# A change to a kernel

A Trainium2 kernel in raw Bass. Each change is traced through the code before it is run; then its result is given, and at the end why.

## The kernel

This version passes the check below. Parts that the changes do not touch are left out, as marked.

~~~python
import concourse.bass as bass
from concourse import mybir
from contextlib import ExitStack
F32 = mybir.dt.float32
F32R = mybir.dt.float32r
BF16 = mybir.dt.bfloat16
FP16 = mybir.dt.float16
I8 = mybir.dt.int8
ALU = mybir.AluOpType
ACT = mybir.ActivationFunctionType
AX = mybir.AxisListType.X
P = 128
B = 8
S = 512
D = 512
T = S // P
C = D // P
H = 16
DH = D // H
HG = P // DH
G = 77
HID = 2048
# ... lines 23 to 27 left out
def f32(ap):
    return ap.bitcast(F32)
class Steps:
    def __init__(self, sem, turn, per, base=0):
        self.sem, self.turn, self.per, self.base, self.done = sem, turn, per, base, 0
    def inc(self, instruction):
        self.done += 1
        instruction.then_inc(self.sem, 1)
    def after(self, k):
        return self.turn * self.per + (self.base + k)
    def join(self, eng):
        eng.wait_ge(self.sem, self.after(self.done))
    def end(self):
        assert self.done == self.per, (self.done, self.per)
def start_at_one(eng, *sems):
    for sem in sems:
# ... lines 44 to 46 left out
        self.nc, self.name, self.stack, self.sems = nc, name, ExitStack(), []
# ... lines 48 to 55 left out
    def sb(self, name, shape, dt=F32):
        return self.stack.enter_context(self.nc.sbuf_tensor(f"{self.name}_{name}", shape, dt))
    def ps(self, name, shape):
        return self.stack.enter_context(self.nc.psum_tensor(f"{self.name}_{name}", shape, F32))
    def sem(self, name):
        self.sems.append(self.nc.alloc_semaphore(f"{self.name}_{name}"))
        return self.sems[-1]
# ... lines 63 to 66 left out
def split3(nc, out, lhs, rhs, ks):
    terms = [(0, 0), (0, 1), (1, 0)]
    for i, k in enumerate(ks):
        for j, (a, b) in enumerate(terms):
            last = nc.tensor.matmul(out, lhs(a, k), rhs(b, k), start=(i == 0 and j == 0),
                                    stop=(i == len(ks) - 1 and j == len(terms) - 1))
    return last
def make_identity(pool, ident, sem):
    pool.memset(ident, 0.0).then_inc(sem, 1)
    pool.wait_ge(sem, 1)
    pool.affine_select(out=ident, in_=ident, compare_op=ALU.not_equal, fill=1.0, base=0,
                       pattern=[[-1, P]], channel_multiplier=1).then_inc(sem, 1)
class Weights:
    def __init__(self, ps, names, stages):
        self.names, self.stages = names, stages
        self.loaded = [ps.sem(f"w_loaded{i}") for i in range(2)]
        self.hi_done, self.lo_done = ps.sem("w_hi"), ps.sem("w_lo")
    def load(self, eng):
        for i, (dram, _, _) in enumerate(self.names):
            if i >= 2:
                eng.wait_ge(self.lo_done, i - 1)
            eng.dma_start(self.stages[i % 2], kxn(dram)).then_inc(self.loaded[i % 2], 16)
    def hi(self, act):
        for i, (_, hi, _) in enumerate(self.names):
            act.wait_ge(self.loaded[i % 2], 16 * (i // 2 + 1))
            act.activation(hi, self.stages[i % 2], ACT.Copy).then_inc(self.hi_done, 1)
    def lo(self, dve):
        for i, (_, hi, lo) in enumerate(self.names):
            dve.wait_ge(self.hi_done, i + 1)
# ... lines 96 to 102 stand in the diff
    SLOTS = 6
    HALF = N // 2
# ... lines 105 to 107 left out
    ORDER = [("rq", 0), ("rk", 0), ("rq", 1), ("rk", 1), ("e", 0), ("rq", 2), ("rk", 2), ("e", 1), ("e", 2),
             ("rq", 3), ("rk", 3), ("e", 3), ("rq", 4), ("rk", 4), ("e", 4), ("e", 5), ("k", 0), ("k", 1),
# ... lines 110 to 116 stand in the diff
        BV = ps.sb("bv", [P, D])
        X = ps.sb("x", [P, NT, D])
# ... lines 119 to 130 stand in the diff
        undo = ps.sb("undo", [P, 2])
        x_ps = [ps.ps(f"x{i}", [P, C, P]) for i in range(2)]
        bank = [ps.ps(f"bank{i}", [P, 512]) for i in range(RING)]
        TERNARY = [SW[i][:].bitcast(BF16)[:, 0:C * HID] for i in range(2)]
        NAMES = ("lq", "lk", "k", "v", "next_k", "next_q")
        ln = LayerNorm(ps, XROW, XROW)
        shift = ps.sb("shift", [P, T])
        s_row, s_rown, s_frow, s_rows, s_norm = (ps.sem(n) for n in ("row", "rown", "frow", "rows", "norm"))
# ... lines 139 to 150 stand in the diff
        def width(t):
            return min(P, N - t * P)
        def columns(t):
            return slice(t * P, t * P + width(t))
        def masked_of(t):
            return [i for i, (u, _) in enumerate(MASKED) if u == t]
        def chunk(i):
            return slice(CHUNK * i, CHUNK * i + CHUNK)
        def quarter(i):
            return SW[1][:, chunk(i)].rearrange("p (k n) -> p k n", k=C)
        stage = {"lq": quarter(0), "lk": quarter(1), "k": quarter(2), "v": XROW[:], "next_k": FROW[:],
                 "next_q": RQS[:, 0:C, :]}
        def step(name):
            return NAMES.index(name) + 1
# ... lines 165 to 167 left out
        def _(sp):
# ... lines 169 to 188 left out
            values = v1_s.rearrange("b g d -> (b g) d")
# ... lines 190 to 197 left out
            def first(a):
# ... lines 199 to 208 left out
            sp.dma_start(stage["next_q"], kxn(next_wq)).then_inc(s_w["next_q"], 16)
            sp.wait_ge(s_sign, 4)
            sp.dma_start(t1_s, TERNARY[0]).then_inc(s_store, 16)
            for t in range(NT):
                store_values(t)
# ... lines 214 to 224 stand in the diff
        def _(pool):
            make_identity(pool, ident[:], s_ident)
            for i in range(2):
                pool.memset(E[i][:], 0.0).then_inc(s_ident, 1)
            pool.memset(ones[:], 1.0).then_inc(s_ident, 1)
# ... lines 230 to 232 left out
        def _(pe):
# ... lines 234 to 248 left out
                    else:
                        pe.wait_ge(taken[kind], i + 1)
# ... lines 251 to 266 stand in the diff
                    for c in range(C):
# ... lines 268 to 285 left out
        def _(act):
# ... lines 287 to 292 stand in the diff
            def next_rows():
                act.wait_ge(s_rows, ROWS_N)
                for t in range(T):
                    act.activation(XROW[:, t, :], XROW[:, t, :], ACT.Identity, bias=shift[:, t:t + 1],
                                   scale=ln.rstd[:, t:t + 1]).then_inc(s_norm, 1)
            def free_of(name):
                if name == "v":
                    act.wait_ge(made["rq"], NT)
                elif name == "next_k":
                    act.wait_ge(made["rk"], NT)
                elif name == "next_q":
# ... lines 304 to 317 stand in the diff
            for kind, i in ORDER:
                src = out(kind, i)
                if kind == "rq":
                    act.wait_ge(made["rq"], i + 1)
# ... lines 322 to 350 left out
        def _(dve):
            def low(n):
                dve.wait_ge(s_hi, step(n))
                dve.tensor_tensor(W[n][1][:], stage[n], f32(W[n][0][:]), ALU.subtract).then_inc(s_lo, 1)
# ... lines 355 to 358 left out
            def mean(i):
# ... lines 360 to 363 left out
                me.inc(dve.tensor_scalar(wmean[:, i:i + 1], wmean[:, i:i + 1], 1.0 / (D * HID), 1e-5, ALU.mult, ALU.max))
                me.join(dve)
# ... lines 366 to 371 stand in the diff
                dve.tensor_scalar(T8[:, chunk(j)], SW[i][:, chunk(j)], wscale[:, i:i + 1], None,
                                  ALU.mult).then_inc(s_whole, 1)
            dve.wait_ge(s_ident, 2)
# ... lines 375 to 395 stand in the diff
                    ("e", 4): lambda: low("next_k"), ("e", 5): lambda: whole(0, 2), ("e", 6): lambda: whole(0, 3),
                    ("e", 7): lambda: sums(1, 0), ("v", 0): lambda: sums(1, 1), ("v", 1): lambda: sums(1, 2),
                    ("v", 2): lambda: sums(1, 3), ("v", 3): lambda: mean(1)}
            for kind, i in ORDER:
# ... lines 400 to 403 left out
                    dve.tensor_copy(RK[0:n, i, :], src[0:n, :]).then_inc(taken["rk"], 1)
# ... lines 405 to 407 left out
                elif kind == "e":
# ... lines 409 to 411 left out
                    for j in range(1, HG, 2):
                        rows = slice(DH * j, DH * j + DH)
                        dve.tensor_copy(E[i % 2][rows, :, j, :], src[rows, :].rearrange("p (c n) -> p c n", c=C)[:, :, DH * j:DH * j + DH]
# ... lines 415 to 425 stand in the diff
        self.X, self.XN = X, XN
        self.stats = ps.sb("ln_stats", [P, T, 6])
        self.mv = ps.sb("ln_mv", [P, T, 2])
        self.var = ps.sb("ln_var", [P, T])
        self.rstd = ps.sb("ln_rstd", [P, T])
# ... lines 431 to 441 left out
    def moments(self, dve, me):
        for t in range(T):
            self.statistics(dve, t, me)
        self.aggregate(dve, me)
    def statistics(self, dve, t, me):
        me.inc(dve.bn_stats(self.stats[:, t, :], self.X[:, t, :]))
    def aggregate(self, dve, me):
# ... lines 449 to 453 left out
        dve.tensor_scalar(self.var[:], self.mv[:, :, 1], EPS, None, ALU.add).then_inc(self.s_var, 1)
    def scale(self, dve, b, me):
        dve.wait_ge(self.s_rstd, b + 1)
# ... lines 457 to 463 stand in the diff
    AV = [("j", "av", -1, {AV_AT: (1, 3)}), ("m", 1, 4)]
    Q = [("j", "q", 3, {Q_AT: (1, 5)}), ("m", 1, 6)]
    SUM = [("j", "sum", -1, {}), ("m", 1, 7)]
    TAIL = [("j", "bs", -1, {}), ("j", "bo", -1, {}), ("j", "nm", 1, {}), ("m", 2, 0), ("j", "k", 3, {K_AT: (2, 1)})]
    def own(kind, c, ahead=0):
        return ("j", kind, c + ahead * C, {})
    ORDER = [
# ... lines 471 to 479 left out
    LAST_STEP = HEAD + AV + [("out", 0), ("s", 1), ("out", 1), ("s", 2)] + SUM + [("out", 2), ("s", 3), ("out", 3)] + TAIL
    RELATIVE = ("av", "q", "sum", "bs", "bo", "nm", "k")
    N_MAX = 2 * T
# ... lines 483 to 488 stand in the diff
    def here(turn):
        return turn if isinstance(turn, int) else MIDDLE
    def order(turn, i):
# ... lines 492 to 498 stand in the diff
            elif token[0] == "j":
                _, kind, rel, inner = token
                rel = i + rel if kind in RELATIVE else rel
                inner = {at: (i + n, m) for at, (n, m) in inner.items() if exists(i + n)}
                if exists(rel):
                    todo.append(("j", (kind, rel, turn), inner))
# ... lines 505 to 513 stand in the diff
                [token[1] for turn in range(B) for i in range(C) for token in order(turn, i) if token[0] == "j"] + LATE]
    def place(job):
        kind, rel, turn = job
# ... lines 517 to 529 stand in the diff
        FT = [ps.sb(f"ft{h}", [P, C, S], F32R) for h in "hl"]
# ... lines 531 to 533 left out
        KT = [[ps.sb(f"k{h}{i}", [P, S], F32R) for i in range(C)] for h in "hl"]
# ... lines 535 to 542 stand in the diff
        O = ps.sb("o", [P, T, P])
# ... lines 544 to 556 stand in the diff
        taken = {n: ps.sem(f"taken_{n}") for n in KINDS}
        high = {n: ps.sem(f"high_{n}") for n in ("x", "f", "e", "k")}
        s_sn, s_max, s_st, s_exp, s_pv, s_sum = (ps.sem(n) for n in ("sn", "max", "st", "exp", "pv", "sum"))
        s_nextw, s_nexto, s_nextx, s_nexthi, s_nextlo, s_x1, s_xadd, s_rows = (
            ps.sem(n) for n in ("nextw", "nexto", "nextx", "nexthi", "nextlo", "x1", "xadd", "rows"))
        s_bias, s_bohi, s_bolo, s_gate, s_tanh, s_undo, s_conv = (
            ps.sem(n) for n in ("bias", "bohi", "bolo", "gate", "tanh", "undo", "conv"))
        block = ps.block()
        def wait_some(eng, sem, value):
# ... lines 566 to 572 stand in the diff
            ahead()
# ... lines 574 to 585 left out
        def _(sp):
# ... lines 587 to 615 left out
            sp.sem_inc(s_x, 16)
# ... lines 617 to 636 stand in the diff
            for group in range(HT // HG):
# ... lines 638 to 654 left out
            sp.wait_ge(s_conv, 16 + HT * 16)
# ... lines 656 to 668 stand in the diff
            for i, row in enumerate((0, DH)):
                pool.memset(f32(lead.pick[row:row + 1, :]), 1.0).then_inc(s_ones, 1)
                pool.wait_ge(s_ones, 7 + i)
            def step(turn, i):
                n = turn * C + i
                if i == 3 and here(turn) < B - 2:
                    ln.pool_power(pool, turn + 2)
                pool.wait_ge(s_exp, n * T + 2)
                wait_some(pool, made["sum"], n)
                pool.tensor_tensor(ES[:], E[0][:], E[1][:], ALU.add).then_inc(s_sum, 1)
                for k in (2, 3):
                    pool.wait_ge(s_exp, n * T + k + 1)
                    pool.wait_ge(s_sum, n * 3 + k - 1)
                    pool.tensor_tensor(ES[:], ES[:], E[k][:], ALU.add).then_inc(s_sum, 1)
# ... lines 683 to 690 stand in the diff
                out = bank(task)
# ... lines 692 to 711 left out
                elif kind == "e":
                    pe.wait_ge(taken["q"], n + 1)
# ... lines 714 to 719 stand in the diff
                    pe.wait_ge(s_max, n * N_MAX + N_MAX)
# ... lines 721 to 737 left out
                else:
                    src, whole = {"bs": (ST, "sum"), "bo": (OT, "av")}[kind]
# ... lines 740 to 756 left out
            def for_maximum(turn, rel, m):
                n, c = turn * C + rel, rel % C
                if m == 0:
                    pe.wait_ge(taken["e"], n + 1)
                    pe.wait_ge(taken["k"], n + 1)
                wait_some(pe, s_max, n * N_MAX + m)
                for r in range(2):
                    own = heads(2 * (m % 2) + r)
                    last = pe.matmul(sn_ps[:, r, :], QT[0][c][own, m // 2 * P:m // 2 * P + P], KT[0][c][own, :],
                                     start=True, stop=True)
                last.then_inc(s_sn, 1)
# ... lines 768 to 783 left out
            def step(turn, i):
                for token in order(turn, i):
                    if token[0] == "out":
                        first_rows(token[1])
                    elif token[0] == "s":
                        scores(turn, i, token[1])
                    elif token[0] == "m":
                        for_maximum(turn, token[1], token[2])
                    elif token[0] == "j":
                        job(token[1], token[2])
# ... lines 794 to 810 stand in the diff
            clock(pe, step, ahead, late)
        @block.scalar
        def _(act):
            act.sem_inc(s_norm, T)
            def job(task):
# ... lines 816 to 838 left out
                elif kind == "av":
# ... lines 840 to 842 left out
                    act.activation(OT[:], src, ACT.Copy).then_inc(taken["av"], 1)
                else:
                    wait_some(act, made["bs"], n)
                    act.activation(ST[:], src, ACT.Copy).then_inc(taken["sum"], 1)
            def numerators(turn, i, k):
                n = turn * C + i
                act.wait_ge(s_st, n * T + k + 1)
                if here(turn) * C + i:
                    if k < T - 1:
                        act.wait_ge(s_pv, n * 3 - 2 + k)
                    else:
                        act.wait_ge(made["av"], n)
                    act.wait_ge(s_sum, n * 3 - 3 + max(k, 1))
                act.activation(E[k][:], st_ps[:], ACT.Exp, scale=SCALE).then_inc(s_exp, 1)
            def normalised(b, part):
                if part == 0:
                    act.wait_ge(s_dve, b * ROWS_N + ROWS_N)
                for t in (2 * part, 2 * part + 1):
                    act.activation(X[:, t, :], X[:, t, :], ACT.Identity, bias=shift[:, t:t + 1],
                                   scale=ln.rstd[:, t:t + 1]).then_inc(s_norm, 1)
            def step(turn, i):
                for token in order(turn, i):
                    if token[0] == "s":
                        numerators(turn, i, token[1])
                    elif token[0] == "norm":
                        normalised(turn + token[2], token[1])
                    elif token[0] == "j":
                        job(token[1])
# ... lines 871 to 885 stand in the diff
            def following(i):
# ... lines 887 to 896 left out
        def _(dve):
            dve.sem_inc(s_dve, ROWS_N)
            dve.sem_inc(ln.s_var, 1)
            def job(task):
# ... lines 901 to 928 left out
            def maximum(turn, rel, m):
                n, c = turn * C + rel, rel % C
                dve.wait_ge(s_sn, n * N_MAX + m + 1)
                if m == 0:
                    wait_some(dve, made["nm"], n - 1)
                dve.tensor_reduce(MX[c % 2][:, m // 2, 2 * DH * (m % 2):2 * DH * (m % 2) + DH + 1:DH], sn_ps[:], AX, ALU.max,
                                  negate=True).then_inc(s_max, 1)
# ... lines 936 to 950 left out
            rows0 = Steps(s_rows, 0, lead.ROWS_N)
# ... lines 952 to 960 left out
            def step(turn, i):
                for token in order(turn, i):
                    if token[0] == "out":
                        first_rows(token[1])
                    elif token[0] == "m":
                        maximum(turn, token[1], token[2])
                    elif token[0] == "j":
# ... lines 968 to 993 stand in the diff
            def late():
# ... lines 995 to 1021 left out
class Lead:
    ROWS_N = LayerNorm.DVE_N + 5 + T + 1
    def __init__(self, tile, Wo, bo, gx, g, undo_s, conv_w, conv_b):
        self.Wo, self.bo, self.gx, self.g, self.undo_s, self.conv_w, self.conv_b = Wo, bo, gx, g, undo_s, conv_w, conv_b
        self.pick = tile("pick", [P, P], F32R)
        self.BO = tile("out_bias", [P, D], F32R)
        self.TG, self.TGX, self.undo = (tile(n, [P, 2]) for n in ("gate", "gate_x", "undo_both"))
# ... lines 1029 to 1034 left out
    def quantised_rows(self, dve, XN, me, first_factors_read=None, rows_read=None):
# ... lines 1036 to 1048 left out
        last = pe.matmul(out[:, t * P:t * P + P], columns[:, t:t + 1].broadcast_to([P, P]), ident,
                         start=True, stop=True)
# ... lines 1051 to 1055 left out
        W1 = ps.sb("w1", [P, C, HID], BF16)
        W2 = ps.sb("w2", [P, HT, D], BF16)
        CW, CB, pick, BO, TG, TGX, undo = lead.CW, lead.CB, lead.pick, lead.BO, lead.TG, lead.TGX, lead.undo
        XQ, F1 = lead.XQ, lead.F1
        DG = ps.sb("dg", [P, HT * 3, DH])
        ident = ps.sb("ident", [P, P])
# ... lines 1062 to 1080 left out
        ln = LayerNorm(ps, X, XN)
        s_ident, s_undo2, s_w2, s_dg = (ps.sem(n) for n in ("ident", "undo2", "w2load", "dg"))
        s_w1 = [ps.sem(f"w1load{i}") for i in range(GROUPS)]
        s_x, s_o, s_store = ps.sem("x"), ps.sem("o"), ps.sem("store")
        s_ohi, s_olo, s_x1, s_xadd, s_rows, s_cols = (ps.sem(n) for n in ("ohi", "olo", "x1", "xadd", "rows", "cols"))
# ... lines 1086 to 1090 left out
        ROWS_N = lead.ROWS_N
# ... lines 1092 to 1306 left out
            def high(a):
                act.wait_ge(s_o, a * 16 + 16)
                act.activation(OH[:], f32(OL[:]), ACT.Copy).then_inc(s_ohi, 1)
# ... lines 1310 to 1536 left out
def context_attention_pass(nc, x2_s, g, bq, bo, k1_s, v1_s, x3_s, next_w, WQ, WO, X, XN, NEXT):
# ... lines 1538 to 1545 left out
    AHEAD = [("x", c, 0) for c in range(C)] + [("q", c, 0) for c in range(3)]
    LATE = [("att", 2, B - 1), ("att", 3, B - 1)] + [("out", t, B - 1) for t in range(T)]
    MIDDLE = 2
    def jobs_of(turn, c):
        here = MIDDLE if not isinstance(turn, int) else turn
# ... lines 1551 to 1554 left out
    SEQUENCE = AHEAD + [job for turn in range(B) for job in whole(turn)] + LATE
    def place(turn, job):
        kind, i, b = job
        if isinstance(b, int):
            return SEQUENCE.index(job), 0
        lag = next(d for group in TURN for k, n, d in group if (k, n) == (kind, i))
        return SEQUENCE.index((kind, i, MIDDLE + lag)), turn - MIDDLE
    def former(turn, job):
        at, shift = place(turn, job)
        if at < 2:
            return None
        kind, i, b = SEQUENCE[at - 2]
        return kind, i, shift + b
    with Pass(nc, "xat") as ps:
        W = {"q": WQ, "o": WO}
        ident = ps.sb("ident", [P, P])
        BQ = ps.sb("bq", [P, C])
        BO = ps.sb("bo", [P, D])
        TG = ps.sb("tg", [P, 2])
        XR = ps.sb("xr", [P, T, D])
        XT = [ps.sb(f"xt{h}", [P, C, S], F32R) for h in "hl"]
# ... lines 1576 to 1579 left out
        MX = [ps.sb(f"mx{i}", [P, HG, T]) for i in range(2)]
        SM = [ps.sb(f"sm{i}", [P, HG, T, G]) for i in range(2)]
        E = [ps.sb(f"e{i}", [P, HG * T, G]) for i in range(2)]
# ... lines 1583 to 1588 left out
        pj_ps = [ps.ps(f"pj{i}", [P, 512]) for i in range(2)]
        s_v4 = s_ps[:, :, 0:T * G].rearrange("p j (t g) -> p j t g", t=T)
        ln = LayerNorm(ps, X, XN)
        s_ident, s_cols, s_act0, s_pool = (ps.sem(n) for n in ("ident", "cols", "act0", "pool"))
        s_x, s_xr, s_v, s_store, s_dve = (ps.sem(n) for n in ("x", "xr", "v", "store", "dve"))
# ... lines 1594 to 1600 left out
        STAGE = ps.sb("stage", [P, C, D])
# ... lines 1602 to 1875 left out
            def normalise(b, part, first=False):
                me = Steps(s_dve, b, ln.DVE_N)
                if part == 0:
                    dve.wait_ge(s_x, b * 16 + 16)
                    ln.moments(dve, me)
                else:
                    me.done = 2 * T + 1
                    dve.wait_ge(made["x"], b * C)
                    ln.scale(dve, b, me)
# ... lines 1885 to 1921 left out
def recurrence_pass(nc, x3_s, gates, wo, uo, bo, in_c, xt_s, WO, YC, XT, WX, X, XN):
    with Pass(nc, "rec") as ps:
        WU = [[ps.sb(f"wu{n}{h}", [P, C, D], F32R) for h in "hl"] for n in range(3)]
        ident = ps.sb("ident", [P, P])
# ... lines 1926 to 1929 left out
        ones = ps.sb("ones", [2, 2])
        BO = ps.sb("bo", [P, D])
        XW = ps.sb("xw", [P, C, S])
        SW = ps.sb("sw", [P, C, D])
        C2 = ps.sb("c2", [P, C, S])
        CH = [ps.sb(f"c{h}", [P, C, S], F32R) for h in "hl"]
# ... lines 1936 to 1942 left out
        pj_ps = [ps.ps(f"pj{i}", [P, 512]) for i in range(2)]
        s_ident, s_cols, s_act0, s_dve0 = (ps.sem(n) for n in ("ident", "cols", "act0", "dve0"))
        ln = LayerNorm(ps, X, XN)
        s_wl = [ps.sem(f"wl{i}") for i in range(4)]
        s_whi, s_wlo = ps.sem("whi"), ps.sem("wlo")
        s_x, s_store, s_dve, s_pj, s_xw, s_hi, s_lo = (
            ps.sem(n) for n in ("x", "store", "dve", "pj", "xw", "hi", "lo"))
# ... lines 1950 to 1958 left out
        def load(eng, i):
            eng.dma_start(whole_stages[stage_of(i)], kxn(names[i][0])).then_inc(s_wl[stage_of(i)], 16)
# ... lines 1961 to 2004 left out
        def _(pe):
# ... lines 2006 to 2017 left out
            def gate_part(m, n, part, alone):
                W, R = ((WX, XT), (WU, CH))[part]
# ... lines 2020 to 2183 left out
def output_pass(nc, x3_s, xt_s, g, WO, YC, XT7, out):
    RING = 3
    ORDER = [B - 1] + list(range(B - 1))
    with Pass(nc, "out") as ps:
        TG = ps.sb("tg", [P, 2])
        X = [ps.sb(f"x{i}", [P, T, D]) for i in range(RING)]
        XW = [ps.sb(f"xw{i}", [P, C, S]) for i in range(RING)]
        XT = [[ps.sb(f"xt{h}{i}", [P, C, S], F32R) for h in "hl"] for i in range(2)]
        Z = [ps.sb(f"z{i}", [P, T, D]) for i in range(2)]
        z_ps = [ps.ps(f"zp{i}", [P, T, 512]) for i in range(2)]
        s_tg, s_tanh = ps.sem("tg"), ps.sem("tanh_g")
        s_xw = [ps.sem(f"xw{i}") for i in range(RING)]
        s_rows = [ps.sem(f"rows{i}") for i in range(RING)]
        s_store = [ps.sem(f"store{i}") for i in range(RING)]
        s_hi, s_lo, s_z, s_add, s_th, s_out = (ps.sem(n) for n in ("hi", "lo", "z", "add", "th", "out"))
# ... lines 2199 to 2234 left out
            def high(n):
                r = n % RING
                act.wait_ge(s_xw[r], ((n - 1) // RING if r == 0 else n // RING) * 16 + 16)
                if n >= 3:
                    act.wait_ge(s_z, (n - 1) * T)
                if n >= 4:
                    act.wait_ge(s_lo, n - 2)
                act.activation(XT[n % 2][0][:], XW[r][:], ACT.Copy).then_inc(s_hi, 1)
# ... lines 2243 to 2269 left out
            def low(n):
                dve.wait_ge(s_hi, n)
                dve.tensor_tensor(XT[n % 2][1][:], XW[n % RING][:], f32(XT[n % 2][0][:]),
                                  ALU.subtract).then_inc(s_lo, 1)
# ... lines 2274 to 2299 left out
def build(nc, I, out):
    def scratch(name, shape, dt=F32):
        return nc.dram_tensor(name, shape, dt).ap()
    routers = scratch("routers", (B, P, C, P))
    context_keys = scratch("context_keys", (P, C * B * G))
    context_values = scratch("context_values", (B, G, D))
    heads, x2, x3 = (scratch(n, (B, S, D)) for n in ("heads", "x2", "x3"))
    columns = scratch("columns", (B, P, C * S))
    ternary = [scratch(f"ternary{i}", (P, C * HID), BF16) for i in range(2)]
    undo = scratch("undo", (P, 2))
    with ExitStack() as kept:
        def tile(name, shape, dt=F32, stack=kept):
# ... lines 2312 to 2317 stand in the diff
            rows_b = tile("rows_b", [P, T, D], F32, middle)
# ... lines 2319 to 2329 stand in the diff
            context_attention_pass(nc, x2, I["g_xattn"], I["L1_xattn_bq"], I["L1_xattn_bo"],
# ... lines 2331 to 2355 left out
~~~

## The check

Each version is built for the chip and then run in the instruction-level simulator with its race detector on. The run must end, and the outputs must be finite and agree with the reference within bounds. A version can fail by a data race, a semaphore race, a deadlock, NaN or inf, wrong values, a read of memory that it has not written, or a refusal by the build. The simulator fills memory that was never written with NaN and refuses most reads of bytes that still belong to an earlier tile.

## Change 1, to the kernel above

~~~diff
--- before.py
+++ after.py
@@ -96,7 +96,7 @@
             dve.tensor_tensor(lo, self.stages[i % 2], f32(hi), ALU.subtract).then_inc(self.lo_done, 1)
     def wait(self, eng, n=None):
         eng.wait_ge(self.lo_done, len(self.names) if n is None else n)
-def context_pass(nc, ctx, Wlq, Wlk, Wk, Wv, bk, bv, w1, w2, wep_s, k1_s, v1_s, t1_s, t2_s, undo_s, next_wq, next_wk, x, f, WA, WB, XROW, FROW):
+def context_pass(nc, ctx, Wlq, Wlk, Wk, Wv, bk, bv, w1, w2, wep_s, k1_s, v1_s, t1_s, t2_s, undo_s, next_wq, next_wk, x, f, WA, WB, XROW, FROW, ident, stored):
     N = B * G
     NT = -(-N // P)
     RING = 6
@@ -110,7 +110,6 @@
              ("e", 6), ("e", 7)] + [("v", t) for t in range(NT)] + [("k", i) for i in range(2, 2 * C)]
     with Pass(nc, "ctx") as ps:
         W = {"lq": WA, "lk": WB, "v": WA, "k": [ps.sb(f"k{h}", [P, C, D], F32R) for h in "hl"], "next_q": WA, "next_k": WB}
-        ident = ps.sb("ident", [P, P])
         ones = ps.sb("ones", [P, P])
         masks = ps.sb("masks", [P, len(MASKED)])
         BK = ps.sb("bk", [P, C])
@@ -119,12 +118,14 @@
         XT = [ps.sb(f"xt{h}", [P, C, N], F32R) for h in "hl"]
         RQS = ps.sb("rq", [P, SLOTS, D])
         RQ = [RQS[:, i, :] for i in range(SLOTS)]
+        E = [ps.sb(f"e{i}", [P, C, HG, DH]) for i in range(2)]
+        T8 = ps.sb("t8", [P, C * HID], I8)
+        SW = [ps.sb("sw0", [P, C * HID])]
+        ps.sb("gap", [P, 2848])
+        SW.append(ps.sb("sw1", [P, C * HID]))
         RKS = ps.sb("rk", [P, NT * D])
         RK = RKS[:].rearrange("p (t d) -> p t d", t=NT)
         K = RKS[:, 0:C * N].rearrange("p (c n) -> p c n", c=C)
-        E = [ps.sb(f"e{i}", [P, C, HG, DH]) for i in range(2)]
-        SW = [ps.sb(f"sw{i}", [P, C * HID]) for i in range(2)]
-        T8 = ps.sb("t8", [P, C * HID], I8)
         wsum = ps.sb("wsum", [P, 2, 4])
         wmean = ps.sb("wmean", [P, 2])
         wscale = ps.sb("wscale", [P, 2])
@@ -139,12 +140,13 @@
         s_x, s_const, s_ident, s_masks = (ps.sem(n) for n in ("x", "const", "ident", "masks"))
         s_w = {n: ps.sem(f"w_{n}") for n in NAMES}
         s_hi, s_lo, s_xt, s_xhi, s_xlo = (ps.sem(n) for n in ("hi", "lo", "xt", "xhi", "xlo"))
+        s_firsthi, s_firstlo = ps.sem("firsthi"), ps.sem("firstlo")
         made = {n: ps.sem(f"made_{n}") for n in ("rq", "rk", "v", "e", "k")}
         taken = {n: ps.sem(f"taken_{n}") for n in ("rq", "rk", "v", "ea", "ed", "k")}
         s_e = [ps.sem(f"e{i}") for i in range(2)]
         s_store = ps.sem("store")
         s_raw = [[ps.sem(f"raw{i}{j}") for j in range(4)] for i in range(2)]
-        s_total, s_steps, s_whole, s_sign = (ps.sem(n) for n in ("total", "steps", "whole", "sign"))
+        s_total, s_steps, s_whole, s_sign, s_clip = (ps.sem(n) for n in ("total", "steps", "whole", "sign", "clip"))
         STEPS_N = 8
         ROWS_N = 2 * T + 2
         block = ps.block()
@@ -214,11 +216,12 @@
             sp.wait_ge(s_steps, 2 * STEPS_N)
             sp.dma_start(undo_s, undo[:]).then_inc(s_store, 16)
             sp.wait_ge(taken["k"], 2 * C)
-            sp.dma_start(k1_s, RKS[:, 0:C * N]).then_inc(s_store, 16)
-            sp.wait_ge(s_sign, 8)
-            sp.dma_start(t2_s, TERNARY[1]).then_inc(s_store, 16)
+            sp.dma_start(k1_s, RKS[:, 0:C * N]).then_inc(stored, 16)
+            sp.wait_ge(s_sign, 6)
+            sp.wait_ge(s_clip, 2)
+            sp.dma_start(t2_s, TERNARY[1]).then_inc(stored, 16)
             sp.wait_ge(s_frow, 16)
-            sp.wait_ge(s_store, 16 * (NT + 4))
+            sp.wait_ge(s_store, 16 * (NT + 2))
             for i in range(2):
                 sp.wait_ge(s_e[i], 16 * B // 2)
         @block.gpsimd
@@ -251,16 +254,29 @@
             def total(i):
                 pe.wait_ge(s_steps, i * STEPS_N + 4)
                 pe.matmul(x_ps[i][:, 0, 0:4], ones[:], wsum[:, i, :], start=True, stop=True).then_inc(s_total, 1)
+            def first_product(to):
+                for k in range(C):
+                    if k == 2:
+                        pe.wait_ge(s_lo, step("lq"))
+                    for a, h in ((0, 0), (0, 1), (1, 0)):
+                        last = pe.matmul(to[:], XT[a][:, k, columns(0)], WA[h][:, k, :], start=(k == 0 and a == 0 and h == 0),
+                                         stop=(k == C - 1 and a == 1))
+                return last
             for at, (kind, i) in enumerate(ORDER):
                 free(at)
                 to = bank[at % RING]
                 if kind in ("rq", "rk", "v"):
                     n = {"rq": "lq", "rk": "lk", "v": "v"}[kind]
-                    if i == 0:
-                        pe.wait_ge(s_lo, step({"rq": "lq", "rk": "lk", "v": "v"}[kind]))
+                    if at == 0:
+                        pe.wait_ge(s_firstlo, 1)
+                    elif i == 0:
+                        pe.wait_ge(s_lo, step(n))
                     pe.wait_ge(s_xlo, i + 1)
-                    last = split3(nc, to[0:width(i), :], lambda h, k: XT[h][:, k, columns(i)],
-                                  lambda h, k: W[n][h][:, k, :], range(C))
+                    if at == 0:
+                        last = first_product(to)
+                    else:
+                        last = split3(nc, to[0:width(i), :], lambda h, k: XT[h][:, k, columns(i)],
+                                      lambda h, k: W[n][h][:, k, :], range(C))
                 elif kind == "e":
                     pe.wait_ge(taken["rq"], masked_of(TILES_OF[i][-1])[-1] + 1)
                     pe.wait_ge(taken["rk"], TILES_OF[i][-1] + 1)
@@ -287,6 +303,10 @@
             def high(name):
                 act.wait_ge(s_w[name], 16)
                 act.activation(W[name][0][:], stage[name], ACT.Copy).then_inc(s_hi, 1)
+            def high_first():
+                act.wait_ge(s_w["lq"], 16)
+                act.activation(WA[0][:, 0:2, :], stage["lq"][:, 0:2, :], ACT.Copy).then_inc(s_firsthi, 1)
+                act.activation(WA[0][:, 2:C, :], stage["lq"][:, 2:C, :], ACT.Copy).then_inc(s_hi, 1)
             def sign(i, j):
                 act.wait_ge(s_whole, 4 * i + j + 1)
                 act.activation(TERNARY[i][:, chunk(j)], T8[:, chunk(j)], ACT.Sign).then_inc(s_sign, 1)
@@ -304,14 +324,14 @@
                     act.wait_ge(made["v"], NT)
             TODO = {("rq", 0): [("high", "k")], ("rk", 4): [("high", "v"), ("high", "next_k")],
                     ("e", 4): [("sign", 0, 0)], ("e", 5): [("sign", 0, 1)], ("e", 7): [("sign", 0, 2), ("sign", 0, 3)],
-                    ("v", 4): [("high", "next_q")], ("k", 2): [("sign", 1, 0)], ("k", 3): [("sign", 1, 1)],
-                    ("k", 4): [("sign", 1, 2)], ("k", 5): [("sign", 1, 3)], ("k", 7): [("rows",)]}
-            high("lq")
+                    ("v", 4): [("high", "next_q")], ("k", 3): [("sign", 1, 0)], ("k", 4): [("rows",)],
+                    ("k", 6): [("sign", 1, 1)]}
             for t in range(NT):
                 act.wait_ge(s_xt, t + 1)
                 act.activation(XT[0][:, :, columns(t)], x_ps[t % 2][:, :, 0:width(t)], ACT.Copy).then_inc(s_xhi, 1)
-                if t == 1:
-                    high("lk")
+                if t == 2:
+                    high_first()
+            high("lk")
             act.wait_ge(s_masks, len(MASKED))
             act.wait_ge(s_const, 32)
             act.wait_ge(s_ident, 4)
@@ -366,6 +386,10 @@
                 me.inc(dve.reciprocal(wscale[:, i:i + 1], wmean[:, i:i + 1]))
                 me.inc(dve.tensor_scalar(undo[:, i:i + 1], wmean[:, i:i + 1], 1.0 / 127.0, None, ALU.mult))
                 me.join(dve)
+            def clipped(j):
+                dve.wait_ge(s_whole, 4 + j + 1)
+                dve.tensor_scalar(TERNARY[1][:, chunk(j)], T8[:, chunk(j)], 1.0, -1.0, ALU.min,
+                                  ALU.max).then_inc(s_clip, 1)
             def whole(i, j):
                 if i:
                     dve.wait_ge(s_sign, j + 1)
@@ -375,21 +399,27 @@
             for i, (t, b) in enumerate(MASKED):
                 lo, hi = max(b * G - t * P, 0), min((b + 1) * G - t * P, P)
                 dve.tensor_reduce(masks[:, i:i + 1], ident[:, lo:hi], AX, ALU.add).then_inc(s_masks, 1)
-            low("lq")
             for t in range(NT):
                 dve.wait_ge(s_xhi, t + 1)
                 dve.tensor_tensor(XT[1][:, :, columns(t)], x_ps[t % 2][:, :, 0:width(t)], f32(XT[0][:, :, columns(t)]),
                                   ALU.subtract).then_inc(s_xlo, 1)
                 if t == 2:
-                    low("lk")
+                    dve.wait_ge(s_firsthi, 1)
+                    dve.tensor_tensor(WA[1][:, 0:2, :], stage["lq"][:, 0:2, :], f32(WA[0][:, 0:2, :]),
+                                      ALU.subtract).then_inc(s_firstlo, 1)
+                    dve.wait_ge(s_hi, 1)
+                    dve.tensor_tensor(WA[1][:, 2:C, :], stage["lq"][:, 2:C, :], f32(WA[0][:, 2:C, :]),
+                                      ALU.subtract).then_inc(s_lo, 1)
+            low("lk")
             dve.wait_ge(s_const, 32)
             dve.wait_ge(s_ident, 4)
-            def next_rows():
-                me = Steps(s_rows, 0, ROWS_N)
+            rows0 = Steps(s_rows, 0, ROWS_N)
+            def next_moments():
                 dve.wait_ge(s_row, 16)
-                ln.moments(dve, me)
+                ln.moments(dve, rows0)
+            def next_shift():
                 dve.wait_ge(ln.s_rstd, 1)
-                me.inc(dve.scalar_tensor_tensor(shift[:], ln.mv[:, :, 0], -1.0, ln.rstd[:], ALU.mult, ALU.mult))
+                rows0.inc(dve.scalar_tensor_tensor(shift[:], ln.mv[:, :, 0], -1.0, ln.rstd[:], ALU.mult, ALU.mult))
             TODO = {("rk", 0): lambda: low("k"), ("rk", 1): lambda: sums(0, 0), ("e", 0): lambda: sums(0, 1),
                     ("rk", 2): lambda: sums(0, 2), ("e", 1): lambda: sums(0, 3), ("e", 2): lambda: mean(0),
                     ("rk", 3): lambda: whole(0, 0), ("e", 3): lambda: whole(0, 1), ("rk", 4): lambda: low("v"),
@@ -415,11 +445,14 @@
                                         ).then_inc(taken["ed"], 1)
                 if (kind, i) in TODO:
                     TODO[kind, i]()
+            next_moments()
             whole(1, 0)
+            next_shift()
             low("next_q")
             for j in range(1, 4):
                 whole(1, j)
-            next_rows()
+            for j in (2, 3):
+                clipped(j)
 class LayerNorm:
     DVE_N = 3 * T + 1
     def __init__(self, ps, X, XN):
@@ -457,7 +490,7 @@
         for t in range(T):
             me.inc(dve.tensor_scalar(self.XN[:, t, :], self.X[:, t, :], self.mv[:, t, 0:1],
                                      self.rstd[:, t:t + 1], ALU.subtract, ALU.mult))
-def attention_pass(nc, x, f, Wv, wep_s, o_s, W_QO, X, F, lead):
+def attention_pass(nc, x, f, Wv, wep_s, o_s, W_QO, X, F, lead, ident, stored):
     QUADS = B * C
     K_AT, Q_AT, AV_AT = 6, 4, 8
     HEAD = [("s", 0), ("m", 1, 2)]
@@ -483,6 +516,14 @@
     AHEAD = ([("x", c, 0) for c in range(C)] + [("f", c, 0) for c in range(C)] +
              [("q", 0, 0), ("k", 0, 0), ("e", 0, 0), ("q", 1, 0), ("k", 1, 0), ("e", 1, 0),
               ("q", 2, 0), ("k", 2, 0), ("nm", 0, 0)])
+    WIDE = 2 * C
+    FIRST_MAX = {("q", 1): {6: (0, 0)}, ("k", 1): {1: (0, 1), 9: (0, 2)}, ("q", 2): {8: (0, 4)},
+                 ("k", 2): {1: (0, 5), 9: (0, 6)}}
+    FIRST_STEP = [("s", 0), ("m", 1, 1), ("first", 0), ("j", "v", 0, {}), ("m", 1, 2), ("s", 1), ("first", 1),
+                  ("m", 1, 3), ("first", 2), ("j", "v", 1, {}), ("m", 1, 4), ("first", 3),
+                  ("j", "q", 3, {Q_AT: (1, 5)}), ("m", 1, 6), ("norm", 0, 1), ("norm", 1, 1), ("s", 2), ("j", "v", 2, {}),
+                  ("j", "x", C, {}), ("m", 1, 7), ("j", "x", C + 1, {}), ("j", "e", 2, {}), ("s", 3), ("j", "v", 3, {}),
+                  ("j", "x", C + 2, {})] + TAIL
     LATE = [(kind, -1, B) for kind in ("av", "sum", "bs", "bo")]
     MIDDLE = 2
     TOP = P - DH + 1
@@ -492,7 +533,8 @@
         def exists(n):
             return 0 <= here(turn) * C + n < QUADS
         todo = []
-        for token in LAST_STEP if (here(turn), i) == (B - 1, C - 1) else ORDER[i](i):
+        special = {(0, 0): FIRST_STEP, (B - 1, C - 1): LAST_STEP}
+        for token in special[here(turn), i] if (here(turn), i) in special else ORDER[i](i):
             if token[0] == "m":
                 if exists(i + token[1]):
                     todo.append(("m", i + token[1], token[2]))
@@ -505,9 +547,9 @@
                 else:
                     todo += [("m", n, m) for n, m in inner.values()]
             elif token[0] == "norm":
-                if 2 <= here(turn) + token[2] < B:
+                if (here(turn), i) == (0, 0) or 2 <= here(turn) + token[2] < B:
                     todo.append(token)
-            elif token[0] in ("s", "out") or here(turn) < B - 2:
+            elif token[0] in ("s", "out", "first") or here(turn) < B - 2:
                 todo.append(token)
         return todo
     SEQUENCE = [(kind, here(turn) * C + rel) for kind, rel, turn in AHEAD +
@@ -517,13 +559,13 @@
         return SEQUENCE.index((kind, here(turn) * C + rel))
     def former(job):
         at, turn = place(job), job[2]
-        if at < 2:
+        ring = 2 if at >= WIDE else C
+        if at < ring or at in (WIDE, WIDE + 1):
             return None
-        kind, n = SEQUENCE[at - 2]
+        kind, n = SEQUENCE[at - ring]
         return kind, turn * C + (n - here(turn) * C)
     with Pass(nc, "att") as ps:
         W = {"q": W_QO[0], "k": W_QO[1], "v": [ps.sb(f"wv{h}", [P, C, D], F32R) for h in "hl"]}
-        ident = ps.sb("ident", [P, P])
         ones = ps.sb("ones", [P, DH])
         share = ps.sb("share", [P, P], F32R)
         XT = [ps.sb(f"xt{h}", [P, C, S], F32R) for h in "hl"]
@@ -535,8 +577,6 @@
         V = ps.sb("v", [P, T, D])
         MX = [ps.sb(f"mx{i}", [P, T, TOP]) for i in range(2)]
         NM = [ps.sb(f"nm{i}", [P, S], F32R) for i in range(2)]
-        E = [ps.sb(f"num{k}", [P, HG, S]) for k in range(T)]
-        ES = ps.sb("es", [P, HG, S])
         OT = ps.sb("ot", [P, S])
         ST = ps.sb("sums", [P, S])
         RD = ps.sb("rd", [P, T, HG])
@@ -544,13 +584,16 @@
         st_ps = ps.ps("st", [P, HG, 512])
         sn_ps = ps.ps("sn", [P, 2, 512])
         pj_ps = [ps.ps(f"pj{i}", [P, 512]) for i in range(2)]
-        w = Weights(ps, [(Wv, W["v"][0][:], W["v"][1][:])], [E[0][:]])
         ln = LayerNorm(ps, X, X)
         shift = ps.sb("shift", [P, T])
+        E = [ps.sb(f"num{k}", [P, HG, S]) for k in range(T)]
+        ES = ps.sb("es", [P, HG, S])
+        w = Weights(ps, [(Wv, W["v"][0][:], W["v"][1][:])], [E[0][:]])
         ROWS_N = 2 * T + 2
         s_norm = ps.sem("norm")
         KINDS = ("x", "f", "q", "e", "k", "v", "nm", "av", "sum", "bs", "bo")
-        s_ident, s_ones = ps.sem("ident"), ps.sem("ones")
+        ps.sems.append(stored)
+        s_ones = ps.sem("ones")
         s_x, s_f, s_store, s_dve = (ps.sem(n) for n in ("x", "f", "store", "dve"))
         s_wr = [ps.sem(f"wr{c}") for c in range(C)]
         made = {n: ps.sem(f"made_{n}") for n in KINDS}
@@ -566,7 +609,8 @@
             if not isinstance(value, int) or value > 0:
                 eng.wait_ge(sem, value)
         def bank(job):
-            return pj_ps[place(job) % 2][:]
+            at = place(job)
+            return st_ps[:, at % C, :] if at < WIDE else pj_ps[at % 2][:]
         def heads(j):
             return slice(DH * j, DH * j + DH)
         def clock(eng, step, ahead, late, following=None):
@@ -617,20 +661,21 @@
             sp.sem_inc(s_f, 16)
             for c in range(C):
                 load_routers(0, c)
-            w.load(sp)
+            sp.wait_ge(s_ones, 1)
+            for row in (0, DH):
+                sp.dma_start(OT[row:row + 1, :], lead.bo.rearrange("(o n) -> o n", o=1)).then_inc(s_bias, 16)
+            sp.dma_start(lead.TG[:], lead.g.partition_broadcast(P)).then_inc(s_gate, 16)
+            sp.dma_start(lead.TGX[:], lead.gx.partition_broadcast(P)).then_inc(s_gate, 16)
             sp.wait_ge(made["x"], C)
             load_x(1)
+            sp.wait_ge(stored, 32)
+            w.load(sp)
             sp.wait_ge(made["f"], C)
             load_f(1)
             for c in range(2):
                 sp.wait_ge(made["e"], c + 1)
                 load_routers(1, c)
-            sp.dma_start(lead.TG[:], lead.g.partition_broadcast(P)).then_inc(s_gate, 16)
-            sp.dma_start(lead.TGX[:], lead.gx.partition_broadcast(P)).then_inc(s_gate, 16)
             sp.dma_start(lead.undo[:], lead.undo_s).then_inc(s_undo, 16)
-            sp.wait_ge(s_ones, 5)
-            for row in (0, DH):
-                sp.dma_start(OT[row:row + 1, :], lead.bo.rearrange("(o n) -> o n", o=1)).then_inc(s_bias, 16)
             turn(0, first=True)
             sp.dma_start(lead.CW[:].rearrange("p (i k) -> p i k", k=3),
                          lead.conv_w.rearrange("(i p) o k -> p i (o k)", p=P)).then_inc(s_conv, 16)
@@ -656,13 +701,12 @@
             sp.wait_ge(s_store, QUADS * 16)
         @block.gpsimd
         def _(pool):
-            make_identity(pool, ident[:], s_ident)
             ln.pool_setup(pool)
+            pool.memset(OT[:], 0.0).then_inc(s_ones, 1)
+            for i in range(2):
+                pool.memset(MX[i][:], 0.0).then_inc(s_ones, 1)
             pool.memset(ones[:], 1.0).then_inc(s_ones, 1)
             pool.memset(f32(share[:]), 1.0).then_inc(s_ones, 1)
-            for i in range(2):
-                pool.memset(MX[i][:], 0.0).then_inc(s_ones, 1)
-            pool.memset(OT[:], 0.0).then_inc(s_ones, 1)
             pool.sem_inc(ln.s_rstd, 1)
             pool.memset(f32(lead.pick[:]), 0.0).then_inc(s_ones, 1)
             pool.wait_ge(s_ones, 6)
@@ -683,8 +727,6 @@
             clock(pool, step, lambda: ln.pool_power(pool, 1), lambda: ln.pool_power(pool, B))
         @block.tensor
         def _(pe):
-            pe.wait_ge(s_ident, 2)
-            pe.wait_ge(s_ones, 5)
             def job(task, inner={}):
                 kind, rel, turn = task
                 n, c = turn * C + rel, rel % C
@@ -714,6 +756,8 @@
                     pe.wait_ge(s_wr[c], (turn + rel // C) * 16 + 16)
                     last = pe.matmul(out, WR[:, c, :], QF[c % 2][:], start=True, stop=True)
                 elif kind == "v":
+                    if isinstance(n, int) and n == 0:
+                        w.wait(pe)
                     last = split3(nc, out, lambda h, k: FT[h][:, k, c * P:c * P + P],
                                   lambda h, k: W["v"][h][:, k, :], range(C))
                 elif kind == "nm":
@@ -794,17 +838,12 @@
             def ahead():
                 for task in AHEAD:
                     if task[0] == "nm":
-                        for m in range(6, N_MAX):
-                            for_maximum(0, 0, m)
-                    job(task)
-                    if task[:2] in (("q", 1), ("k", 1), ("e", 1), ("q", 2), ("k", 2)):
-                        m = [("q", 1), ("k", 1), ("e", 1), ("q", 2), ("k", 2)].index(task[:2])
-                        for_maximum(0, 0, m)
-                        if m == 4:
-                            for_maximum(0, 0, 5)
-                for m in range(2):
-                    for_maximum(0, 1, m)
-                w.wait(pe)
+                        pe.wait_ge(s_ones, 5)
+                        for_maximum(0, 0, 7)
+                    job(task, FIRST_MAX.get(task[:2], {}))
+                    if task[:2] == ("e", 1):
+                        for_maximum(0, 0, 3)
+                for_maximum(0, 1, 0)
             def late():
                 for task in LATE:
                     job(task)
@@ -871,15 +910,14 @@
             def ahead():
                 for task in AHEAD:
                     job(task)
-                    if task[:2] == ("k", 1):
+                    if task[:2] == ("e", 1):
+                        act.wait_ge(s_bias, 32)
+                        act.activation(lead.BO[:], OT[:], ACT.Copy).then_inc(s_bohi, 1)
+                        act.wait_ge(s_gate, 32)
+                        act.activation(lead.TG[:], lead.TG[:], ACT.Tanh).then_inc(s_tanh, 1)
+                        act.activation(lead.TGX[:], lead.TGX[:], ACT.Tanh).then_inc(s_tanh, 1)
+                    if task[:2] == ("q", 2):
                         w.hi(act)
-                for part in range(2):
-                    normalised(1, part)
-                act.wait_ge(s_bias, 32)
-                act.activation(lead.BO[:], OT[:], ACT.Copy).then_inc(s_bohi, 1)
-                act.wait_ge(s_gate, 32)
-                act.activation(lead.TG[:], lead.TG[:], ACT.Tanh).then_inc(s_tanh, 1)
-                act.activation(lead.TGX[:], lead.TGX[:], ACT.Tanh).then_inc(s_tanh, 1)
             def late():
                 for task in LATE:
                     job(task)
@@ -968,26 +1006,22 @@
                         for n, m in token[2].values():
                             maximum(turn, n, m)
                         job(token[1])
+                    elif token[0] == "first":
+                        normalise(1, token[1])
                     elif token[0] in PARTS:
                         normalise(turn + 2, PARTS[token[0]] + (token[1] if token[0] == "stat" else 0))
             def ahead():
-                dve.wait_ge(s_ones, 4)
+                dve.wait_ge(s_ones, 3)
                 for task in AHEAD:
                     if task[0] == "nm":
-                        for m in range(6, N_MAX):
-                            maximum(0, 0, m)
+                        maximum(0, 0, 7)
+                    for n, m in FIRST_MAX.get(task[:2], {}).values():
+                        maximum(0, n, m)
                     job(task)
-                    if task[:2] in (("q", 1), ("k", 1), ("e", 1), ("q", 2), ("k", 2)):
-                        m = [("q", 1), ("k", 1), ("e", 1), ("q", 2), ("k", 2)].index(task[:2])
-                        maximum(0, 0, m)
-                        if m == 4:
-                            maximum(0, 0, 5)
-                    if task[:2] == ("k", 1):
-                        w.lo(dve)
-                for m in range(2):
-                    maximum(0, 1, m)
-                for part in range(4):
-                    normalise(1, part)
+                    if task[:2] == ("e", 1):
+                        maximum(0, 0, 3)
+                maximum(0, 1, 0)
+                w.lo(dve)
                 low = slice(DH, DH + 1)
                 dve.wait_ge(s_bohi, 1)
                 dve.tensor_tensor(lead.BO[low, :], OT[low, :], f32(lead.BO[low, :]), ALU.subtract).then_inc(s_bolo, 1)
@@ -2312,6 +2346,8 @@
             return stack.enter_context(nc.sbuf_tensor(name, shape, dt))
         def halves(name, stack=kept):
             return [tile(f"{name}_{h}", [P, C, D], F32R, stack) for h in "hl"]
+        ident = tile("ident", [P, P])
+        stored = nc.alloc_semaphore("stored")
         rows = tile("rows", [P, T, D])
         weights_a, weights_b = halves("weights_a"), halves("weights_b")
         with ExitStack() as middle:
@@ -2319,11 +2355,11 @@
             context_pass(nc, I["ctx_1024"], I["L0_xattn_Wlq"], I["L0_xattn_Wlk"], I["L1_xattn_Wk"],
                          I["L1_xattn_Wv"], I["L1_xattn_bk"], I["L1_xattn_bv"], I["L0_ffn_w1"], I["L0_ffn_w2"],
                          routers, context_keys, context_values, ternary[0], ternary[1], undo, I["L0_xattn_Wq"],
-                         I["L0_xattn_Wk"], I["x"], I["fside_BxSxS_0"], weights_a, weights_b, rows, rows_b)
+                         I["L0_xattn_Wk"], I["x"], I["fside_BxSxS_0"], weights_a, weights_b, rows, rows_b, ident, stored)
             with ExitStack() as both:
                 lead = Lead(lambda name, shape, dt=F32: tile(name, shape, dt, both), I["L0_xattn_Wo"], I["L0_xattn_bo"],
                             I["g_xattn"], I["g_ffn"], undo, I["L0_ffn_conv_w"], I["L0_ffn_conv_b"])
-                attention_pass(nc, I["x"], I["fside_BxSxS_0"], I["L0_xattn_Wv"], routers, heads, [weights_a, weights_b], rows, rows_b, lead)
+                attention_pass(nc, I["x"], I["fside_BxSxS_0"], I["L0_xattn_Wv"], routers, heads, [weights_a, weights_b], rows, rows_b, lead, ident, stored)
                 quantised_ffn_pass(nc, I["x"], heads, ternary[0], ternary[1], x2, I["L1_xattn_Wq"], I["L1_xattn_Wo"],
                                    weights_a, weights_b, rows, rows_b, lead)
             row_weights = [halves(f"row_weights{n}", middle) for n in range(3)]
~~~

### Trace

1. Hunks in order.
 - context_pass: `ident` and `stored` become parameters. SBUF order becomes E, T8, SW0, a 2848-word gap, SW1, RKS. New semaphores `s_firsthi`, `s_firstlo`, `s_clip`.
 - sp: the `k1_s` and `t2_s` stores count on `stored`; the sign wait becomes 6 plus `s_clip` 2; the `s_store` wait becomes NT+2.
 - PE: `first_product`. Act: `high_first`, and the sign/rows TODO moves. DVE: `clipped`, the split first low part, `next_moments`/`next_shift`.
 - attention_pass: `WIDE`, `FIRST_MAX`, `FIRST_STEP`; `former` and `bank` use four st banks for positions 0–7.
 - E, ES and the weight stage move to the end of the allocations. The sp load order and the Pool memset order change.
 - PE: `w.wait(pe)` moves from `ahead` into job "v". Act: `w.hi` moves after ("q",2). DVE: `w.lo` moves to the end of its jobs.
 - build: `ident` and `stored` are made outside the passes.

2. Do the context store counts still match? `stored` takes two increments of 16, and attention waits `sp.wait_ge(stored, 32)`, so only the full total passes. `s_store` loses those two stores, and its wait falls from NT+4 to NT+2. `ps.sems.append(stored)` puts the semaphore in the attention pass's list, after the context pass has finished using it. The counts agree.

3. Does the ternary split cover all chunks? Signs are four for i=0 plus (1,0) and (1,1), so `s_sign` reaches 6. `clipped` runs for j=2,3, so `s_clip` reaches 2. In bytes, TERNARY[1] chunks 2 and 3 occupy 8192..16383 of SW1, which is fp32 chunk 1. `whole(1,1)` read that chunk, and `clipped(j)` waits `s_whole` >= 4+j+1, i.e. 7 and 8, after it. Signs 0 and 1 overwrite fp32 chunk 0, and their `s_whole` waits of 5 and 6 follow `whole(1,0)`. For an int8 integer, min 1 and max -1 equals its sign. Closed.

4. Is the first product complete? For each k the pairs are (0,0), (0,1), (1,0). Start is set only at k=0, and stop at k=3 with a=1. `s_firstlo` >= 1 covers halves k=0,1, and through the DVE's `s_firsthi` wait also the high part. At k=2 `s_lo` >= 1 covers the rest. `high_first` raises `s_hi` to 1 and `high("lk")` raises it to 2, matching step("lk")=2. Sound.

5. Can act's early ("rows",) lock up? Act stops after k 4 for `s_rows`; DVE reaches `next_moments` after its own ORDER loop. Which engine takes "k" and "v" is in left-out lines. The earlier text already stopped act after k 2 on `s_whole` >= 5, also produced after that DVE loop, so the dependence is of the same kind and starts later. `next_shift` then needs only Pool's `s_rstd` and an earlier `s_var`. No cycle appears in the printed lines.

6. PSUM rings: positions 0–7 use st bank at%4 with former at-4; 8 and 9 are first users of the pj banks; from 10 the former is at-2. Position 12 (k 1) waits for position 10 (e 0). No slot lacks a predecessor.

7. Maxima order in `ahead`. DVE runs m0 before job q1, m1 and m2 before k1, m3 after e1, m4 before q2, m5 and m6 before k2, m7 at nm, then (1,0). PE issues the same sequence. Each `for_maximum` waits `s_max` >= n*8+m, e.g. 8 for (1,0), which m0..m7 supply. Consistent.

8. Pool: OT, MX0, MX1, ones, share and pick give `s_ones` 1..6. sp waits 1 for OT, DVE waits 3 for MX, PE waits 5, Pool waits 6. These fit the new order.

9. Who still reads E[0] when attention starts using it as numerators? `[E[0][:]]` is the stage for Wv. `w.load(sp)` writes it after `stored` 32. `w.hi(act)` reads it on act after ("q",2), before any Exp on that queue. `w.lo(dve)` reads it in `dve.tensor_tensor(lo, self.stages[i % 2], f32(hi), ...)`, now issued after `maximum(0, 1, 0)`, the last maximum of `ahead`.

10. Who writes E[0] next? FIRST_STEP begins `("s", 0)`. Act runs numerators(0,0,0): `act.wait_ge(s_st, 1)`; `if here(turn) * C + i` is 0, so there are no more waits; then `act.activation(E[k][:], st_ps[:], ACT.Exp...)` with k=0 overwrites E[0]. The only possible ordering is through PE's `s_st` increment.

11. Does PE issue scores(0,0,0) after `lo_done`? Formerly `w.wait(pe)` ended PE's `ahead`, before the first step. Now it stands under `kind == "v"` with n == 0. FIRST_STEP's order is s 0, m (1,1), first, then `("j", "v", 0, {})`, so the wait follows the scores. PE's `ahead` ends with `for_maximum(0, 1, 0)`, whose waits are `taken["e"]` 2, `taken["k"]` 2 and `s_max` 8.

12. Could another condition order it indirectly? The body of `scores` is in left-out lines. It may wait for `taken["nm"]`, but the "nm" job lies in AHEAD, and the DVE's AHEAD loop ends before `w.lo`. Even a wait on `s_max` 9 would only reach `maximum(0,1,0)`, again before `w.lo`. The unchanged scores lines had no need of `lo_done`, since `ahead` gave it. Act itself never waits `lo_done`, and its `ahead` holds nothing that depends on a DVE instruction after `w.lo`. The `s_bolo` increment comes after `w.lo`, but it serves the output bias and no printed line ties scores to it.

13. Timing by hand: PE issues the maximum's matmuls for (1,0), then scores. DVE must reduce 1024 columns from PSUM and then read 2048 fp32 columns of E[0], [128, 4, 512]. Act meanwhile needs only the four-head scores to start overwriting. The overlap is likely as well as unordered. The Trainium skill's overview says engines run in parallel and only semaphores order them, and unsynchronised access to the same memory is a hazard.

14. Remaining places. `ident` is built in the context pass and no longer rebuilt, so the removed `s_ident` wait is replaced by the pass boundary. E[1..3] and ES are written after act has passed `w.loaded`, hence after `stored`. The early attention tiles must lie below SW1; the total cannot be formed because shapes are left out. `normalised(1, part)` waits `s_dve` 2*ROWS_N, which the four `("first", part)` tokens supply before the norm tokens.

15. Weighing: the counts, the ring and the memory hand-over close as far as printed. The unordered pair, DVE's read of E[0] in `w.lo` against act's Exp write to E[0], stands on every schedule, since no printed chain links them. Wrong V values could follow, but the race detector would report the pair first. A data race is forecast; the residual doubt is the unseen `scores` waits and the SBUF layout.

Verdict before the run: it fails with a data race (chance of passing: 14 in 100).

### Result

The version failed with a data race.

~~~text
RaceCondition: Single-core race (core 0)
WRITE(att_num0) without proper synchronization with prior op READ(att_num0) which is DVE instruction #110, but this WRITE is only synchronized with DVE instructions through #108.
Prior Instruction I-5473 : DVE TensorTensor wait:S[att_w_hi]>=1 out=[dt.float32r@att_wvl_set:[[2048, 128], [1, 2048]]] in=[dt.float32@att_num0_set:[[2048, 128], [1, 2048]], dt.float32@att_wvh_set:[[2048, 128], [1, 2048]]] op=AluOpType.subtract  update:S[att_w_lo]++1
Current Instruction I-4710 : ACT Activation wait:S[att_st]>=1 out=[dt.float32@att_num0_set:[[2048, 128], [1, 2048]]] in=[dt.float32@att_st_set:[[2048, 128], [1, 2048]], 0, 0.1767766952966369, 0] func=ActivationFunctionType.Exp  update:S[att_exp]++1
~~~

## Trying a fix

Step 11 found it: att_num0 is E[0], the READ is the TensorTensor of w.lo, DVE #110, and the WRITE is the first Exp, ordered only through #108. Act must itself see att_w_lo reach 1 before step 0; PE then keeps its later wait under "v".

~~~diff
--- before.py
+++ after.py
@@ -919,4 +919,5 @@
                     if task[:2] == ("q", 2):
                         w.hi(act)
+                w.wait(act)
             def late():
                 for task in LATE:
~~~

Act now waits for the one increment of lo_done before any Exp, so the write to E[0] follows the subtraction. A cycle is unlikely: w.lo needs w_hi, which act has already raised, and maximum(0, 1, 0), which the printed lines tie only to work of ahead. No count or space changes. What remains is a second fault hidden behind this one, in the unseen score waits or the shared SBUF. Chance of passing: 80 in 100.

The patched version passed the check.

The run confirms that the patch orders act's first numerator behind `w.lo` and that no second fault shows in this check; the patched version was not run on a chip. It cures the fault. A wait on act itself is one way and not the only one: before the change PE's earlier wait ordered the pair through `s_st`. `("s", 0)` opens FIRST_STEP, so in the printed lines only the numerator's own wait on `s_st` stands between the new wait and the overwrite; the rest of `clock` is left out. It gives up the overlap of that numerator with the subtraction; it adds no wait on PE, whose wait under `"v"` stays after the first score. Printed lines show no other place to mend.

## Why change 1 failed

The rule is that memory which one engine reads may be overwritten by another only when a chain of semaphore waits puts the write behind every such read. It comes from the check's message and from the Trainium skill's architecture overview: engines run in parallel and synchronise only through semaphores. Before the change `w.wait(pe)` ended PE's `ahead`, so the first score, and through it act's first numerator, came behind `lo_done`.

On a chip Exp could replace Wv values before the subtract reads them, spoiling the low part of Wv (not run).

The trace in hindsight. Steps 9 to 11 decided the case and hold. The counts of step 2 hold, but its words that the context pass has finished using `stored` go too far: no printed wait of that pass covers the two stores any more, so they may still be landing until attention's wait for 32. Step 12 rested on the left-out body of `scores`; the message settles it, since the wait on att_st brought no order behind the subtraction. Step 5 leaned on a left-out engine assignment and step 14 on an unprinted layout and on the pass boundary. The first message left those open; the patched version's pass shows no fault from them in this check.

To carry over. When a wait is moved later, list every buffer it guarded, including a staging buffer reused as an output, and check that each overwrite is still ordered behind the reads, by that wait or by another.
